# A change to a kernel

A Trainium2 kernel in Tile for eight cores. Each change is traced through the code before it is run; then its result is given, and at the end why.

## The inputs

From the reference program:

~~~python
kernel_name = 'mk_sandwich_d1_jaxref_r4_3758f4'
_drawn_inputs = setup_float32
def setup_float32(seed: int=0):
    np.random.seed(seed)
    _w = jnp.asarray
    def _L0_attn_setup():
        import jax, jax.numpy as jnp
        import numpy as np
        H_HEADS = 16
        SEG = 64
        EPS = 1e-06
        key = jax.random.key(0)
        ks = jax.random.split(key, 6)
        B, T, D = (2, 1024, 256)
        sc = 1.0 / np.sqrt(D)
        return {'x': jax.random.normal(ks[0], (B, T, D), jnp.float32), 'norm_w': jnp.ones((D,), jnp.float32), 'Wq': jax.random.normal(ks[1], (D, D), jnp.float32) * sc, 'Wk': jax.random.normal(ks[2], (D, D), jnp.float32) * sc, 'Wv': jax.random.normal(ks[3], (D, D), jnp.float32) * sc, 'Wo': jax.random.normal(ks[4], (D, D), jnp.float32) * sc, 'Wu': jax.random.normal(ks[5], (D, D), jnp.float32) * sc}
    _L0_attn_in = _L0_attn_setup()
    def _L0_ffn_setup():
        import jax, jax.numpy as jnp
        import numpy as np
        H = 256
        I = 256
        E = 16
        K = 4
        LIMIT = 7.0
        ALPHA = 1.702
        EPS = 1e-05
        key = jax.random.key(0)
        ks = jax.random.split(key, 8)
        x = jax.random.normal(ks[0], (2, 128, H), dtype=jnp.float32)
        norm_scale = jnp.ones((H,), dtype=jnp.float32)
        wg = jax.random.normal(ks[1], (H, E), dtype=jnp.float32) * 0.02
        bg = jax.random.normal(ks[2], (E,), dtype=jnp.float32) * 0.02
        w1 = jax.random.normal(ks[3], (E, H, 2 * I), dtype=jnp.float32) * 0.02
        b1 = jax.random.normal(ks[4], (E, 2 * I), dtype=jnp.float32) * 0.02
        w2 = jax.random.normal(ks[5], (E, I, H), dtype=jnp.float32) * 0.02
        b2 = jax.random.normal(ks[6], (E, H), dtype=jnp.float32) * 0.02
        return {'x': x, 'norm_scale': norm_scale, 'wg': wg, 'bg': bg, 'w1': w1, 'b1': b1, 'w2': w2, 'b2': b2}
    _L0_ffn_in = _L0_ffn_setup()
    _d = {'L0_attn_x': _L0_attn_in['x'], 'L0_attn_norm_w': _L0_attn_in['norm_w'], 'L0_attn_Wq': _L0_attn_in['Wq'], 'L0_attn_Wk': _L0_attn_in['Wk'], 'L0_attn_Wv': _L0_attn_in['Wv'], 'L0_attn_Wo': _L0_attn_in['Wo'], 'L0_attn_Wu': _L0_attn_in['Wu'], 'L0_ffn_norm_scale': _L0_ffn_in['norm_scale'], 'L0_ffn_wg': _L0_ffn_in['wg'], 'L0_ffn_bg': _L0_ffn_in['bg'], 'L0_ffn_w1': _L0_ffn_in['w1'], 'L0_ffn_b1': _L0_ffn_in['b1'], 'L0_ffn_w2': _L0_ffn_in['w2'], 'L0_ffn_b2': _L0_ffn_in['b2']}
    _x0 = _d['L0_attn_x']
    _d['L0_attn_x'] = jax.random.normal(jax.random.fold_in(jax.random.key(0), 1), (2, 2048, 256), dtype=_x0.dtype)
    del _x0
    return _d
def setup_float32(seed=0):
    import zlib
    import numpy as np
    out = dict(_drawn_inputs(seed))
    spreads = {'L0_attn_norm_w': (1.0, 0.2), 'L0_ffn_norm_scale': (1.0, 0.6)}
    factors = {'L0_attn_Wu': 4.224,
     'L0_ffn_wg': 4.835,
     'L0_ffn_bg': 8.0,
     'L0_ffn_w1': 4.676,
     'L0_ffn_b1': 8.0,
     'L0_ffn_w2': 4.537,
     'L0_ffn_b2': 26.988}
    for name, (base, spread) in spreads.items():
        noise = np.random.default_rng([zlib.crc32(name.encode()), seed]).standard_normal(out[name].shape)
        drawn = base * np.exp(spread * noise) if base else spread * noise
        out[name] = jnp.asarray(drawn.astype(out[name].dtype))
    for name, factor in factors.items():
        out[name] = (out[name] * factor).astype(out[name].dtype)
    return out
def setup_inputs():
    return {k: jnp.asarray(v).astype(jnp.bfloat16) for k, v in setup_float32(0).items()}
~~~

## The kernel

This version passes the check below. Parts that the changes do not touch are left out, as marked.

~~~python
import math
import ml_dtypes
import numpy as np
import concourse.bass as bass
from concourse import mybir
BF = mybir.dt.bfloat16
F32 = mybir.dt.float32
A = mybir.ActivationFunctionType
O = mybir.AluOpType
X = mybir.AxisListType.X
G8 = [list(range(8))]
BIG = 1.0e30
ALPHA = 1.702
# ... lines 14 to 19 stand in the diff
    p = np.arange(128)
    ident = np.eye(128)
    tri = (p[:, None] <= p[None, :]).astype(np.float32)
    sel8 = (p[:, None] // 16 == np.arange(8)[None, :]).astype(np.float32)
    seg = (p[:, None] // 64 == np.arange(2)[None, :]).astype(np.float32) / 64.0
    par = ((p[:, None] // 16) % 2).astype(np.float32)
    m34 = np.concatenate([np.repeat(1 - par, 17, axis=1), np.repeat(par, 17, axis=1)], axis=1)
    cb = np.concatenate([ident, tri, sel8, seg, m34], axis=1).astype(ml_dtypes.bfloat16)
    same = (p[:, None] // 64) == (p[None, :] // 64)
    mcur = ((p[None, :] <= p[:, None]) & same) / ((p[:, None] % 64 + 1) * 16.0)
    nh = np.full((128, 4), -0.5)
    d0 = np.ones((128, 32))
    eps = np.tile(np.array([[1e-5, 1e-5 * 1e-6, 1e-5 * 1e-5]]), (128, 1))
    cf = np.concatenate([mcur, 1 - par, par, nh, d0, eps], axis=1).astype(np.float32)
    tab = np.zeros((8, 128, 128), np.float32)
    tb = np.zeros((8, 128, 20), np.float32)
    n = np.arange(32)
    for c in range(8):
        q = c % 4
        for t in range(4):
# ... lines 40 to 46 left out
def kernel(tc, ins, outs):
    nc = tc.nc
    V, S, P, T, D = nc.vector, nc.scalar, nc.gpsimd, nc.tensor, nc.sync
# ... lines 50 to 55 left out
    gt_d = [nc.dram_tensor("gate_rows%d" % c, [16, 128 * len(ch)], BF) for c, ch in enumerate(CHUNKS)]
# ... lines 57 to 59 left out
        tc.add_manual_dep(i.ins, w.ins.name, mybir.DependencyInfo(mybir.DependencyClass.Sync, mybir.DependencyReason.DATA), reason="later")
    with tc.sbuf_pool(name="sb", bufs=1) as sb, tc.psum_pool(name="ps", bufs=6) as pp, tc.psum_pool(name="pc", bufs=1) as pcc:
        def t_(shape, dt, name, bufs=None, tag=None):
# ... lines 63 to 80 left out
        D.dma_start(out=x[0][:], in_=xv[0])
        S.dma_start(out=x[1][:], in_=xv[1])
        D.dma_start(out=cb[:], in_=cb_d[:, :])
        D.dma_start(out=cf[:], in_=cf_d[:, :])
# ... lines 85 to 88 left out
        ldw("k", S)
        ldw("v", D)
        nwr = t_([2, 128], BF, "nwr")
        S.dma_start(out=nwr[:], in_=ins["L0_attn_norm_w"].rearrange("(o p) -> o p", o=2))
        ldw("u", D)
        ldw("q", S)
        ldw("o", D)
        D.dma_start(out=tab[:], in_=tab_d[bass.ds(pid, 1)].rearrange("a p f -> (a p) f"))
        D.dma_start(out=tbb[:], in_=tb_d[bass.ds(pid, 1)].rearrange("a p f -> (a p) f"))
# ... lines 98 to 118 left out
        bb = t_([128, 32], F32, "bb")
        P.memset(one1[:], 1.0)
# ... lines 121 to 163 left out
        at = [t_([128, 16, 128], BF, "at%d" % j, bufs=4, tag="at4") for j in range(4)]
        Sb = t_([128, 32, 34], BF, "Sb")
        STr = t_([128, 2, 4, 128], BF, "STr")
        STz = t_([32, 2, 128], BF, "STz")
        pre = t_([128, 4, 2, 17], BF, "pre")
        stt = [t_([128, 2, 8, 17], BF, "stt%d" % j) for j in range(4)]
        rdn = [t_([128, 16], F32, "rdn%d" % j) for j in range(4)]
        NC = len(CHUNKS)
        CW_ = [len(ch) for ch in CHUNKS]
        NW = [128 * w for w in CW_]
        def tc_(f, dt, name):
            return [t_(f(w), dt, name + str(c)) for c, w in enumerate(CW_)]
        att = t_([128, 4, 256], BF, "att")
        x1 = t_([128, 4, 256], F32, "xres")
        x1c = t_([128, 4, 256], F32, "x1c")
        yb = t_([128, 4, 256], BF, "yb")
        ob = t_([128, 4, 256], BF, "ob")
        attT = tc_(lambda w: [128, 2, 128 * w], BF, "attT")
        hl = tc_(lambda w: [128, 2, w, 256], BF, "hl")
        hiT = tc_(lambda w: [128, 2, 128 * w], BF, "hiT")
# ... lines 184 to 189 stand in the diff
        mv4 = tc_(lambda w: [128, w, 2], F32, "mv4")
        r2 = tc_(lambda w: [128, w], F32, "r2")
        r3 = tc_(lambda w: [128, 2, w], F32, "r3")
        r4 = tc_(lambda w: [128, w], F32, "r4")
        sh = tc_(lambda w: [128, w], F32, "sh")
        lg = tc_(lambda w: [128, w, 16], F32, "lg")
        t8 = tc_(lambda w: [128, w, 8], F32, "t8")
        rmx = tc_(lambda w: [128, w], F32, "rmx")
        rep = tc_(lambda w: [128, w, 16], F32, "rep")
        ex = tc_(lambda w: [128, w, 16], F32, "ex")
        en = tc_(lambda w: [128, w, 16], F32, "en")
        gs = tc_(lambda w: [128, w], F32, "gs")
        zw = t_([128, 512], BF, "zw")
        one_f = t_([1, 1], F32, "one_f")
        trib = tri.unsqueeze(1).to_broadcast([128, 4, 128])
        hidx = {}
        for half in range(2):
            for pr in range(2):
                for g in range(4):
                    hidx[half * 8 + g * 2 + pr] = g * 4 + half * 2 + pr
# ... lines 210 to 218 stand in the diff
        boost = [0.0]
        def task(alts, r="", w="", c="", new="", pri=None, lat=0.0):
            tasks.append(dict(bst=boost[0], alts=alts, r=r.split(), w=w.split(), c=c.split(), new=new.split(), pri=pri, lat=lat, i=len(tasks)))
            for k in c.split():
                left[k] = left.get(k, 0) + 1
            return tasks[-1]
        def t1(e, d, fn, **kw):
            return task([(e, d, fn)], **kw)
        def B(key):
            if key not in tl:
                tl[key] = pf(key)
            return tl[key]
        def Bb(key):
            if key not in tl:
                tl[key] = pb(key)
            return tl[key]
        def N(key, shape, dt, tag):
            if key not in tl:
                tl[key] = t_(shape, dt, key, bufs=CAP[tag], tag=tag)
            return tl[key]
        def H(key):
            if key not in tl:
                tl[key] = pcc.tile([128, 2, 256], F32, name=key, tag="acc%d" % (int(key[-1]) % 2))
            return tl[key]
# ... lines 243 to 249 left out
        def copy2(dst, src, da, dd):
            return [("D", dd, lambda: V.tensor_copy(dst(), src())), ("A", da, lambda: S.copy(dst(), src()))]
        def rsq(dst, var, pairs, name, w):
            tmp = t_([128, len(pairs), w], F32, name)
            def f1():
                for i, (eps, scale) in enumerate(pairs):
                    V.tensor_scalar(tmp[:, i], var, scale, eps, op0=O.mult, op1=O.add)
            def f2():
                P.tensor_tensor(dst, tmp[:].rearrange("p a b -> p (a b)"), nhalf[:, 0:w * len(pairs)], op=O.pow)
# ... lines 259 to 270 left out
        def norm(s, dst, k, name):
            def f():
                for j in range(2):
                    V.tensor_scalar(dst[s][:, j], x[s][:, j], mv1[s][:, j, 0:1], r1[s][:, k, j:j + 1], op0=O.subtract, op1=O.mult)
            t1("D", 0.56, f, r="r1%d x%d" % (s, s), w=name + str(s))
        def transp(s, src, dst, name, rk, wk, pri=None, f=FA, w=2):
            def mm():
                p_ = Bb(name)
# ... lines 279 to 281 left out
            t1("E", pe(256 * w, 2 * w, f), mm, r=rk + " cb", w="b:" + name, new="b:" + name)
            task(copy2(lambda: fl(dst), lambda: Bb(name)[:, 0:256 * w], 0.04 + 0.22 * w, 0.07 + 0.13 * w), r="b:" + name, w=wk)
        t1("P", 0.5, lambda: P.memset(zw[:], 0.0), w="zw")
        def tblload():
            P.memset(one_f[:], 0.0)
        t1("P", 0.1, tblload, w="one_f")
        t1("A", 1.4, lambda: S.activation(one_f[:], one_f[:], A.Exp), w="one_f")
        def memva():
            for s in range(2):
                P.memset(va[s][:, :, :, 16:17], 1.0)
        t1("P", 0.3, memva, w="va1")
# ... lines 293 to 295 left out
        t1("E", 2.56, warm, r="zw", new="b:warm", w="b:warm")
# ... lines 297 to 299 left out
        t1("D", 0.9, getpid, w="b4", pri=500)
        for s in range(2):
# ... lines 302 to 307 left out
            t1("P", 0.98, f2, r="t1%d cf" % s, w="r1%d" % s)
        def nwt():
            T.transpose(Bb("pnw")[:, 0:2], nwr[:], ident[0:2, 0:2])
        t1("E", 0.1, nwt, r="nwr cb", w="b:pnw", new="b:pnw")
        t1("A", 0.1, lambda: S.copy(nw[:], Bb("pnw")[:, 0:2]), r="b:pnw", w="nw")
        def wtr(key, w, off, stride):
            for o in range(2):
                for dh in range(2):
                    c = off + dh * stride + o * 128
                    T.transpose(Bb(key)[:, c:c + 128], wn[w][:, o, dh * 128:dh * 128 + 128], ident)
        t1("E", 0.4, lambda: wtr("pwk", "k", 0, 512), r="wk cb", c="b:pwk", new="b:pwk")
        t1("E", 0.4, lambda: wtr("pwk", "v", 256, 512), r="wv cb", c="b:pwk")
        for dh in range(2):
            t1("A", 0.57, lambda dh=dh: S.activation(wkvT[:, dh].rearrange("p a b -> p (a b)"), Bb("pwk")[:, dh * 512:dh * 512 + 512], A.Copy, scale=nw[:, dh:dh + 1]), r="b:pwk nw", w="wkvT%d" % dh)
# ... lines 322 to 329 left out
        def kv_act(j):
            e_ = N("e%d" % j, [128, 256], F32, "e")
            S.activation(e_[:], B("kv%d" % j)[:, 0:256], A.Relu, scale=-1.0)
            S.activation(e_[:], e_[:], A.Exp, scale=-1.0)
        for j in range(4):
            s, jj = j // 2, j % 2
            t1("E", 0.5, lambda j=j: kv_mm(j), r="xnT%d wkvT0 wkvT1" % s, w="b:kv%d" % j, new="b:kv%d" % j)
            t1("A", 0.7, lambda j=j: kv_act(j), r="b:kv%d" % j, w="e:%d" % j, new="e:%d" % j)
            task(copy2(lambda s=s, jj=jj: va[s][:, jj, :, 0:16], lambda j=j: B("kv%d" % j)[:, 256:512].rearrange("p (h v) -> p h v", h=16), 0.45, 0.33), r="b:kv%d va1" % j, w="va%d" % (10 + j))
            t1("D", 0.34, lambda s=s, jj=jj, j=j: V.scalar_tensor_tensor(pk[s][:, jj], B("kv%d" % j)[:, 0:256], 0.0, tl["e%d" % j][:], op0=O.max, op1=O.add), r="b:kv%d e:%d" % (j, j), w="pk%d" % j)
# ... lines 340 to 347 left out
        t1("E", 0.25, pm1, r="a0 a1 cb", w="b:pm", new="b:pm")
        task(copy2(lambda: mT[:].rearrange("p a b -> p (a b)"), lambda: B("pm")[:, 0:16], 0.1, 0.08), r="b:pm", w="mT")
        t1("E", 0.1, pm2, r="mT wu", w="b:pm")
        task(copy2(lambda: vm[:].rearrange("p a b -> p (a b)"), lambda: B("pm")[:, 16:32], 0.1, 0.08), r="b:pm", w="vm")
        gates = {}
        def gather(dst, src, key):
            with tc.collective(replica_groups=G8, shared_outs=[dst[:]], sems=1) as cc:
                (recv,) = cc.sems
                inc = cc.remote_dma_broadcast_einops(dst[:], src, remote_sem=recv, repeat="R p f -> S p R f")
                gates[key] = cc.wait_inc(recv, inc, acquire=[dst[:]])
        t1("P", 0.1, lambda: gather(agm, vm[:].rearrange("p a b -> p (a b)"), "m"), r="vm", w="agm", lat=2.0)
# ... lines 359 to 366 left out
        for j in range(4):
            t1("E", 0.3, lambda j=j: s_mm(j), r="pk%d va%d" % (j, 10 + j), c="b:pS0 b:pS1", new="b:pS0 b:pS1" if j == 0 else "")
        pv = lambda b: B("pS%d" % b)[:, 0:272].rearrange("p (a c) -> p a c", c=34)
        def s_a():
            for q in range(2):
                S.activation(tmpS[1][:, :, 17 * q:17 * q + 17], pv(1)[:, :, 17 * q:17 * q + 17], A.Copy, scale=par[q])
        def s_b(b):
            tv = tmpS[b][:].rearrange("p (j a) c -> p j a c", a=2)
            V.tensor_tensor(Sm[:, :, b], tv[:, :, :, 0:17], tv[:, :, :, 17:34], op=O.add)
        t1("D", 0.35, lambda: V.tensor_tensor(tmpS[0][:], pv(0), m34.unsqueeze(1).to_broadcast([128, 8, 34]), op=O.mult), r="b:pS0", w="tmpS0")
        t1("A", 0.55, s_a, r="b:pS1", w="tmpS1")
# ... lines 378 to 383 left out
        t1("P", 0.1, gs_, r="Sm0 Sm1", w="ags", lat=4.2)
        t1("E", 0.4, lambda: wtr("pwq", "q", 0, 256), r="wq cb", w="b:pwq", new="b:pwq")
        def wqs():
            for dh in range(2):
                S.activation(wqT[:, dh], Bb("pwq")[:, dh * 256:dh * 256 + 256], A.Copy, scale=nw[:, dh:dh + 1])
        def wqd():
            for dh in range(2):
                V.tensor_scalar(wqT[:, dh], Bb("pwq")[:, dh * 256:dh * 256 + 256], nw[:, dh:dh + 1], None, op0=O.mult)
        task([("A", 0.72, wqs), ("D", 0.52, wqd)], r="b:pwq nw", w="wqT")
        t1("E", 0.4, lambda: wtr("pwo", "o", 0, 256), r="wo cb", w="b:pwo", new="b:pwo")
        task(copy2(lambda: woT[:].rearrange("p a b -> p (a b)"), lambda: Bb("pwo")[:, 0:512], 0.48, 0.33), r="b:pwo", w="woT")
# ... lines 395 to 398 left out
        def q_act(s):
            rq = N("rq%d" % s, [128, 512], F32, "rq")
            S.activation(rq[:], B("pq%d" % s)[:], A.Relu, scale=-1.0)
            S.activation(rq[:], rq[:], A.Exp, scale=-1.0)
# ... lines 403 to 410 left out
        def cur_el(s):
            pcm = t_([128, 2, 128], F32, "pcm%d" % s, bufs=1, tag="pcm")
            V.tensor_tensor(pcm[:], B("psc%d" % s)[:, 0:256].rearrange("p (j s) -> p j s", j=2), mcur.unsqueeze(1).to_broadcast([128, 2, 128]), op=O.mult)
            V.tensor_reduce(scw[s][:, :, 32], pcm[:], axis=X, op=O.add)
# ... lines 415 to 419 left out
        def sm_el(s):
            V.scalar_tensor_tensor(scw[s][:, :, 0:32], B("psd%d" % s)[:, 0:64].rearrange("p (j n) -> p j n", j=2), 1.0 / 16.0, tab[:, s * 64:s * 64 + 64].rearrange("p (j n) -> p j n", j=2), op0=O.mult, op1=O.add)
            V.tensor_reduce(smx[s][:], scw[s][:], axis=X, op=O.max, negate=True)
        def sm_exp(s):
            for jj in range(2):
                S.activation(scw[s][:, jj], scw[s][:, jj], A.Exp, bias=smx[s][:, jj:jj + 1], accum_out=sms[s][:, jj:jj + 1])
        def sm_scan(s):
            for jj in range(2):
                V.tensor_tensor_scan(Gs[s][:, jj], d0, scw[s][:, jj, 31::-1], 0.0, op0=O.mult, op1=O.add)
            V.reciprocal(sms[s][:], sms[s][:])
            for jj in range(2):
                V.tensor_scalar(Gr[s][:, jj], Gs[s][:, jj, ::-1].unsqueeze(1).to_broadcast([128, 4, 32]), sms[s][:, jj:jj + 1], None, op0=O.mult)
        def sm_gc(s):
            V.tensor_tensor(gc[:, 2 * s:2 * s + 2], scw[s][:, :, 32], sms[s][:], op=O.mult)
            V.tensor_tensor(srg[s][:], r1[s][:, 1], gc[:, 2 * s:2 * s + 2], op=O.mult)
        def g_mm(s):
            for jj in range(2):
                T.transpose(Bb("pG%d" % s)[:, jj * 128:jj * 128 + 128], Gr[s][:, jj].rearrange("p r n -> p (r n)"), ident)
        def agf(s, jj, E_):
            E_.tensor_scalar(ag[:, 2 * s + jj], x[s][:, jj], mv1[s][:, jj, 0:1], srg[s][:, jj:jj + 1], op0=O.subtract, op1=O.mult)
        t1("D", 0.1, lambda: V.tensor_copy(vma[:], agm[:, bass.ds(reg["b4"], 4), :]), r="agm b4", w="vma")
        t1("D", 0.4, lambda: V.tensor_copy(Sb[:].rearrange("p n f -> p (n f)").rearrange("p (c f) -> p c f", c=4), ags[:, bass.ds(reg["b4"], 4), :]), r="ags b4", w="Sb")
        for s in range(2):
            S_ = str(s)
            transp(s, lambda s=s: a[s], aT[s], "paT" + S_, "a" + S_, "aT" + S_)
            t1("E", 0.7, lambda s=s: w_mm(s), r="wu aT" + S_, w="b:pwT" + S_, new="b:pwT" + S_)
            task(copy2(lambda s=s: fl(wT[s]), lambda s=s: B("pwT%d" % s)[:], 0.48, 0.6), r="b:pwT" + S_, w="wT" + S_)
            t1("E", 0.35, lambda s=s: cur_mm(s), r="aT%d wT%d" % (s, s), w="b:psc" + S_, new="b:psc" + S_)
            t1("D", 0.8, lambda s=s: cur_el(s), r="cf b:psc" + S_, w="scu" + S_)
            t1("E", 0.12, lambda s=s: sm_mm(s), r="vma aT" + S_, w="b:psd" + S_, new="b:psd" + S_)
            t1("D", 0.42, lambda s=s: sm_el(s), r="tab b:psd%d scu%d" % (s, s), w="scw%d smx%d" % (s, s))
            t1("A", 0.62, lambda s=s: sm_exp(s), r="smx" + S_, w="scw%d sms%d" % (s, s))
            t1("D", 0.85, lambda s=s: sm_scan(s), r="cf scw" + S_, w="sms%d Gr%d" % (s, s))
            t1("E", 0.2, lambda s=s: g_mm(s), r="Gr" + S_, w="b:pG" + S_, new="b:pG" + S_)
            task(copy2(lambda s=s: GT[:, s * 256:s * 256 + 256], lambda s=s: Bb("pG%d" % s)[:, 0:256], 0.26, 0.2), r="b:pG" + S_, w="GT" + S_)
            t1("D", 0.3, lambda s=s: sm_gc(s), r="scw%d sms%d r1%d" % (s, s, s), w="gc%d" % s)
            for jj in range(2):
                task([("D", 0.26, lambda s=s, jj=jj: agf(s, jj, V)), ("P", 1.19, lambda s=s, jj=jj: agf(s, jj, P))], r="gc%d" % s, w="ag%d" % (2 * s + jj))
            t1("E", 0.6, lambda s=s: q_mm(s), r="wqT xnT" + S_, w="b:pq" + S_, new="b:pq" + S_)
            t1("A", 1.15, lambda s=s: q_act(s), r="b:pq" + S_, w="rq:" + S_, new="rq:" + S_)
            t1("D", 0.6, lambda s=s: V.scalar_tensor_tensor(pqT[:, :, s * 256:s * 256 + 256], B("pq%d" % s)[:].rearrange("p (a b) -> p a b", a=2), 0.0, tl["rq%d" % s][:].rearrange("p (a b) -> p a b", a=2), op0=O.max, op1=O.add), r="b:pq%d rq:%d" % (s, s), w="pqT" + S_)
            def pkt_mm(s=s):
                for jj in range(2):
                    for h in range(2):
                        T.transpose(Bb("pkp%d" % s)[:, h * 256 + jj * 128:h * 256 + jj * 128 + 128], pk[s][:, jj, h * 128:h * 128 + 128], ident)
            t1("E", 0.35, pkt_mm, r="pk%d pk%d" % (2 * s, 2 * s + 1), w="b:pkp" + S_, new="b:pkp" + S_)
            for i in range(2):
                task([("A", 0.57, lambda s=s, i=i: S.activation(pkT[i][:, :, s * 256:s * 256 + 256], Bb("pkp%d" % s)[:, 0:512].rearrange("p (a b) -> p a b", a=2), A.Copy, scale=par[i])),
                      ("D", 0.39, lambda s=s, i=i: V.tensor_scalar(pkT[i][:, :, s * 256:s * 256 + 256], Bb("pkp%d" % s)[:, 0:512].rearrange("p (a b) -> p a b", a=2), par[i], None, op0=O.mult))], r="cf b:pkp" + S_, w="pkT%d%d" % (s, i))
        mode = {}
        def item(key, d, src, other, rk, wk):
            def fv():
                mode[key] = "V"
                V.tensor_tensor(d(), src(), other, op=O.mult)
            def fa():
                S.copy(d(), src())
            def f2(E_):
                E_.tensor_tensor(d(), d(), other, op=O.mult)
            t = task([("D", 0.6, fv, VB), ("A", 0.48, fa)], r=rk, w="mid:" + key)
            t["item"] = key
            t = task([("D", 0.35, lambda: f2(V), DB), ("P", 1.11, lambda: f2(P))], r="mid:" + key, w=wk)
            t["item2"] = key
        def intra_mm(j, gp):
            for g in (2 * gp, 2 * gp + 1):
                p_ = B("pi%d%d" % (j, g))
                for half in range(2):
                    for pr in range(2):
                        c = half * 2 + pr
                        T.matmul(p_[:, c * 128:c * 128 + 128], pkT[pr][32 * g:32 * g + 32, half, j * 128:j * 128 + 128],
# ... lines 489 to 502 left out
        for half in range(2):
            t1("E", 0.5, lambda half=half: states_mm(half), r="Sb cb", w="b:pT%d" % half, new="b:pT%d" % half)
            task(copy2(lambda half=half: STr[:, half], lambda half=half: B("pT%d" % half)[:].rearrange("p (a b) -> p a b", a=4), 0.48, 0.6), r="b:pT%d" % half, w="STr%d" % half)
        t1("E", 0.15, statez_mm, r="Sb cb", w="b:pz", new="b:pz")
        task(copy2(lambda: STz[:].rearrange("p a b -> p (a b)"), lambda: B("pz")[0:32, 0:256], 0.26, 0.35), r="b:pz", w="STz")
        t1("E", 0.4, prefix_mm, r="STr0 STr1 STz tab", w="b:ppre", new="b:ppre")
        for half in range(2):
            task(copy2(lambda half=half: pre[:, :, half, 0:16].rearrange("p j (g v) -> p v g j", g=4), lambda half=half: B("ppre")[:, half * 68:half * 68 + 64].rearrange("p (v g j) -> p v g j", v=4, g=4), 0.12, 0.13), r="b:ppre", w="pre%d" % half)
        t1("D", 0.08, lambda: V.tensor_copy(pre[:, :, :, 16].rearrange("p j a -> p a j"), B("ppre")[:, 0:136].rearrange("p (a c) -> p a c", a=2)[:, :, 64:68]), r="b:ppre", w="pre2")
        def sttf(j, E_):
            E_.tensor_tensor(stt[j][:], pre[:, j].unsqueeze(2).to_broadcast([128, 2, 8, 17]), sel8.unsqueeze(1).unsqueeze(3).to_broadcast([128, 2, 8, 17]), op=O.mult)
        for j in range(4):
            task([("D", 0.35, lambda j=j: sttf(j, V)), ("P", 0.65, lambda j=j: sttf(j, P))], r="pre0 pre1 pre2", w="stt%d" % j)
# ... lines 516 to 524 left out
        def av_el(j):
            avv = B("av%d" % j)[:, 0:272].rearrange("p (h v) -> p h v", v=17)
            V.tensor_scalar(rdn[j][:], avv[:, :, 16], 1e-6, None, op0=O.add)
            V.reciprocal(rdn[j][:], rdn[j][:])
            V.scalar_tensor_tensor(att[:, j].rearrange("p (h v) -> p h v", h=16), avv[:, :, 0:16], gc[:, j:j + 1], rdn[j][:].unsqueeze(2).to_broadcast([128, 16, 16]), op0=O.mult, op1=O.mult)
# ... lines 530 to 543 left out
        def prod(c, half, vp, gp):
            return N("prod%d%d%d%d" % (c, half, vp, gp), [128, 2, 512], BF, "prod")
        def m_sel(c, half, vp, gp):
# ... lines 547 to 549 left out
            for k in range(2):
                vg = 2 * gp + k
                for i in range(nv):
                    v = vg * 4 + vp * nv + i
                    for jj in range(w):
                        T.matmul(H("hr%d" % c)[:, jj, half * 128 + v:half * 128 + 128:16], prod(c, half, vp, gp)[:, k, i * NW[c] + jj * 128:i * NW[c] + jj * 128 + 128], sel8, start=False, stop=(fin and k == 1 and i == nv - 1 and jj == w - 1))
        def attention(c):
            S_ = str(c)
# ... lines 558 to 560 left out
            hs = sorted(set(j // 2 for j in CHUNKS[c]))
            pqk = " ".join("pqT%d" % q for q in hs)
            gtk = " ".join("GT%d" % q for q in hs)
            for j in CHUNKS[c]:
                q = j // 2
                for gp in range(2):
                    ks = ["pi%d%d" % (j, 2 * gp + k) for k in range(2)]
                    t1("E", 0.4, lambda j=j, gp=gp: intra_mm(j, gp), r="pkT%d0 pkT%d1 pqT%d" % (q, q, q), w=" ".join("b:" + k for k in ks), new=" ".join("b:" + k for k in ks))
# ... lines 569 to 572 left out
            for half in range(2):
                for vp in range(w):
                    for gp in range(2):
                        pk_ = "prod:%d%d%d%d" % (c, half, vp, gp)
                        ks = ["m%d%d%d%d" % (c, half, vp, 2 * gp + k) for k in range(2)]
                        t1("E", 0.3, lambda half=half, vp=vp, gp=gp: m_mm(c, half, vp, gp), r="STr%d %s" % (half, gtk), w=" ".join("b:" + k for k in ks), new=" ".join("b:" + k for k in ks) + " " + pk_, c=pk_)
                        for k in range(2):
                            item(ks[k], lambda half=half, vp=vp, gp=gp, k=k: prod(c, half, vp, gp)[:, k].rearrange("p (a t) -> p a t", a=nv), lambda q=ks[k]: B(q)[:].rearrange("p (a t) -> p a t", a=nv),
                                 pqT[:, half, t0:t0 + NW[c]].unsqueeze(1).to_broadcast([128, nv, NW[c]]), pqk + " b:" + ks[k], pk_ + "/" + str(k))
                        t1("E", 0.25, lambda half=half, vp=vp, gp=gp: m_sel(c, half, vp, gp), r=pk_ + "/0 " + pk_ + "/1 " + pk_, c="H%d" % c)
            for j in CHUNKS[c]:
                t1("E", 0.7, lambda j=j: av_mm(j), r=" ".join("at%d%d" % (j, g) for g in range(4)) + " stt%d pqT%d va%d" % (j, j // 2, 10 + j), w="b:av%d" % j, new="b:av%d" % j)
# ... lines 585 to 587 left out
        def chain(c):
            S_ = str(c)
# ... lines 590 to 601 left out
            t1("P", 0.3 + 0.18 * w, f2, r="t2" + S_, w="r2" + S_)
            g3 = bn(lambda: X1, mv3[s], "l3" + S_, w)
            f3, f4 = rsq(r3[s][:].rearrange("p a b -> p (a b)"), mv3[s][:, :, 1], [(1e-10, 1.0 + 1e-5), (1e-5, 1.0)], "t3" + S_, w)
            def a2():
                for jj in range(w):
                    j = t0 + jj
                    V.scalar_tensor_tensor(X1[:, jj], H("hr" + S_)[:, jj], r2[s][:, jj:jj + 1], x[j // 2][:, j % 2], op0=O.mult, op1=O.add)
# ... lines 609 to 611 left out
            t1("P", 0.3 + 0.34 * w, f4, r="t3" + S_, w="r3" + S_)
            def a3():
                xc = N("xc" + S_, [128, 2, 256], F32, "xc")
                for jj in range(w):
                    V.scalar_tensor_tensor(xc[:, jj], X1[:, jj], mv3[s][:, jj, 0:1], nsb[:], op0=O.subtract, op1=O.mult)
            t1("D", 0.4 * w, a3, r="x1%d nsb" % s, w="xc:" + S_, new="xc:" + S_)
            for jj in range(w):
                t1("A", 0.4, lambda jj=jj: S.activation(hl[s][:, 0, jj], tl["xc" + S_][:, jj], A.Copy, scale=r3[s][:, 0, jj:jj + 1]), r="xc:%d r3%d" % (s, s), w="hi%d%d" % (s, jj))
                t1("D", 0.4, lambda jj=jj: V.scalar_tensor_tensor(hl[s][:, 1, jj], tl["xc" + S_][:, jj], r3[s][:, 0, jj:jj + 1], hl[s][:, 0, jj], op0=O.mult, op1=O.subtract), r="xc:%d r3%d hi%d%d" % (s, s, s, jj), w="lo%d%d" % (s, jj))
# ... lines 621 to 630 left out
            t1("E", 0.15 * w, lambda: rt(0), r="hiT%d wg bgr" % s, w="b:plg0" + S_, new="b:plg0" + S_)
            t1("D", 0.1, lambda: V.tensor_copy(en[s][:], B("plg0" + S_)[:, 0:16 * w].rearrange("p (j e) -> p j e", j=w)), r="b:plg0" + S_, w="en" + S_)
            t1("E", 0.13 * w, lambda: rt(1), r="loT%d wg" % s, w="b:plg1" + S_, new="b:plg1" + S_)
            def tp1():
                V.tensor_tensor(lg[s][:], B("plg1" + S_)[:, 0:16 * w].rearrange("p (j e) -> p j e", j=w), en[s][:], op=O.add)
                for jj in range(w):
                    V.max(t8[s][:, jj], lg[s][:, jj])
                V.tensor_scalar(rmx[s][:], t8[s][:, :, 0], -0.5, None, op0=O.mult)
            def tp2():
                for jj in range(w):
                    S.activation(ex[s][:, jj], lg[s][:, jj], A.Tanh, bias=rmx[s][:, jj:jj + 1], scale=0.5)
            def tp3():
                V.memset(t8[s][:, :, 4:8], BIG)
                for jj in range(w):
                    V.match_replace(rep[s][:, jj], t8[s][:, jj], lg[s][:, jj], BIG)
            def tp4():
                V.tensor_scalar(en[s][:], ex[s][:], 1.0, None, op0=O.add)
                V.tensor_scalar(ex[s][:], ex[s][:], -1.0, 1.0, op0=O.mult, op1=O.add)
                V.scalar_tensor_tensor(en[s][:], rep[s][:], BIG, en[s][:], op0=O.is_equal, op1=O.mult)
                V.reciprocal(ex[s][:], ex[s][:])
                V.tensor_tensor(ex[s][:], en[s][:], ex[s][:], op=O.mult)
                V.tensor_reduce(gs[s][:], ex[s][:], axis=X, op=O.add)
                V.reciprocal(gs[s][:], gs[s][:])
                V.tensor_tensor(gtb[s][:], ex[s][:], gs[s][:].unsqueeze(2).to_broadcast([128, w, 16]), op=O.mult)
            t1("D", 0.7, tp1, r="b:plg1%d en%d" % (s, s), w="lg%d rmx%d" % (s, s))
            t1("A", 0.2 * w, tp2, r="lg%d rmx%d" % (s, s), w="exr%d" % s)
            t1("D", 0.35, tp3, r="lg%d" % s, w="rep%d" % s)
            t1("D", 1.55, tp4, r="rep%d exr%d en%d" % (s, s, s), w="gtb%d" % s)
            def gt_mm():
# ... lines 660 to 667 stand in the diff
            t1("E", 0.1 * w, gt_mm, r="gtb" + S_, w="b:pgt" + S_, new="b:pgt" + S_)
            t1("D", 0.2, gdma, r="b:pgt" + S_, w="gT" + S_)
            t1("X", 3.6, lambda: None, r="gT" + S_, w="gB%d" % s)
            t1("D", 0.08, lambda: V.tensor_tensor(sh[s][:], mv2[s][:, :, 0], r2[s][:], op=O.mult), r="r2%d" % s, w="sh%d" % s)
            for jj in range(w):
                t1("P", 1.19, lambda jj=jj: P.tensor_scalar(YB[:, jj], X1[:, jj], mv3[s][:, jj, 0:1], r3[s][:, 1, jj:jj + 1], op0=O.subtract, op1=O.mult), r="x1%d r3%d" % (s, s), w="yb%d%d" % (s, jj), pri=50)
            for jj in range(w):
                t1("P", 0.89, lambda jj=jj: P.tensor_scalar(XC[:, jj], X1[:, jj], sh[s][:, jj:jj + 1], None, op0=O.subtract), r="x1%d sh%d" % (s, s), w="x1c%d%d" % (s, jj), pri=12)
        TAIL = 10.0
        EX = 1.62
        def moe_begin(s):
            w = CW_[s]
            for jj in range(w):
                T.matmul(H("acc%d" % s)[:, jj], ident, yb[:, CHUNKS[s][0] + jj], start=(jj == 0), stop=False)
            for jj in range(w):
                T.matmul(H("acc%d" % s)[:, jj], gT[s][:, jj * 128:jj * 128 + 128], b2s[:], start=False, stop=False)
        def moe(s):
            first = [True]
            w = CW_[s]
            n_ = NW[s]
            p0 = TAIL + MB[s] + sum(8 * EX * q for q in CW_[s + 1:])
            ybk = " ".join("yb%d%d" % (s, q) for q in range(w))
            for e in range(16):
                n = "%d_%d" % (s, e)
                pr = p0 + (16 - e) * EX * w / 2
                def mm(q, h, e=e):
                    for c in range(2):
# ... lines 695 to 720 stand in the diff
                def sec(e=e, n=n):
                    if first[0]:
                        first[0] = False
                        moe_begin(s)
                    fin = last("Q%d" % s)
                    for jj in range(w):
                        for c in range(2):
# ... lines 728 to 743 stand in the diff
            S_ = str(s)
            w = CW_[s]
            t0 = CHUNKS[s][0]
            lastc = s == NC - 1
            g4 = bn(lambda: H("acc" + S_), mv4[s], "l4" + S_, w)
            f1, f2 = rsq(r4[s][:], mv4[s][:, :, 1], [(1e-5, 1.0)], "t4" + S_, w)
            def a1():
                g4()
                f1()
            pr = 9.0 + (40 if not lastc else 0)
            t1("D", 0.2 + 0.45 * w, a1, r="Q" + S_, w="t4" + S_, pri=pr)
            t1("P", 0.3 + 0.18 * w, f2, r="t4" + S_, w="r4" + S_, pri=pr)
            def fin():
                z = N("z" + S_, [128, 2, 256], F32, "xc")
                for jj in range(w):
                    V.tensor_scalar(z[:, jj], H("acc" + S_)[:, jj], mv4[s][:, jj, 0:1], r4[s][:, jj:jj + 1], op0=O.subtract, op1=O.mult)
                    V.tensor_tensor(ob[:, t0 + jj], z[:, jj], x1c[:, t0 + jj], op=O.add)
            t1("D", 0.7 * w, fin, r="Q%d r4%d %s" % (s, s, " ".join("x1c%d%d" % (s, q) for q in range(w))), w="ob%s BK%s" % (S_, S_), new="xc:z" + S_, c="xc:z" + S_, pri=pr)
            def send():
                ev = t_([128, 8, 256 * w], BF, "ev" + S_, bufs=1, tag="ev")
                gather(ev, ob[:, t0:t0 + w].rearrange("p j d -> p (j d)"), "o" + S_)
                for b in range(2):
                    for q in range(4):
                        D.dma_start(out=out[b, q * 512 + t0 * 128:q * 512 + (t0 + w) * 128].rearrange("(j p) d -> p j d", p=128), in_=ev[:, b * 4 + q].rearrange("p (j d) -> p j d", j=w))
            t1("P", 0.1, send, r="ob" + S_, pri=pr)
        def b1m():
            T.transpose(Bb("pb1")[:, 0:32], b1r[:, 0:256:2], ident[0:32, 0:32])
# ... lines 771 to 777 stand in the diff
            boost[0] = AB[c]
            attention(c)
            chain(c)
            boost[0] = 0.0
            if c > 0:
                moe(c - 1)
                tail(c - 1)
        moe(NC - 1)
        tail(NC - 1)
        for t in tasks:
            t["pred"] = {}
        lw, lr, lc, users = {}, {}, {}, {}
        for t in tasks:
            def dep(o):
                if o is not t:
                    t["pred"][o["i"]] = o
            for k in t["r"]:
                for o in lc.get(k, []):
                    dep(o)
                if k in lw:
# ... lines 798 to 805 left out
                    dep(lw[k])
                for o in lr.get(k, []) + lc.get(k, []):
                    dep(o)
            for k in t["r"]:
                lr.setdefault(k, []).append(t)
            for k in t["c"]:
                lc.setdefault(k, []).append(t)
            for k in t["w"]:
                lw[k], lr[k], lc[k] = t, [], []
            for k in set(q.split("/")[0] for q in t["r"] + t["w"] + t["c"]):
                if ":" in k:
                    users[k] = users.get(k, 0) + 1
        succ = {t["i"]: [] for t in tasks}
        for t in tasks:
            for o in t["pred"].values():
                succ[o["i"]].append(t)
        for t in reversed(tasks):
            bl = max([q["P"] for q in succ[t["i"]]] + [0.0]) + min(q[1] for q in t["alts"]) + 0.2 + t["lat"]
            t["P"] = t["pri"] if t["pri"] is not None else bl
            t["key"] = t["P"] + t["bst"]
# ... lines 826 to 831 stand in the diff
        modes = {}
        def ready_time(t, e):
            v = 9.7
            for k in t["r"]:
                v = max(v, avail.get(k, 0.0))
            for o in t["pred"].values():
                v = max(v, o["end"] + (0.1 if o["eng"] == e else 0.2) + o["lat"])
            return v
# ... lines 840 to 845 stand in the diff
                if len(cap[p_]) < q:
                    return None
                v = max(v, sorted(cap[p_])[q - 1] + 0.2)
            return v
        while rdy:
            best = None
            cands = []
            for t in rdy:
                alts = t["alts"]
                sl = slot_time(t)
                if t.get("item2") and modes[t["item2"]] == "D":
                    alts = [("N", 0.0, None)]
                opts = []
                for e, d, fn, *bias in alts:
                    if e in ("X", "N"):
                        st = ready_time(t, e)
                    else:
                        st = max(free[e], ready_time(t, e), sl or 0.0)
                    fin = st + d + (ADD if t.get("item") and e == "A" else 0.0) + (bias[0] if bias else 0.0)
                    opts.append((fin, st, e, d, fn))
# ... lines 866 to 868 left out
                    cands.append((st, t, e, d, fn, False))
                else:
                    cands.append((st, t, e, d, fn, True))
            ok = [c for c in cands if c[5]]
            if not ok:
                raise RuntimeError("no schedulable task")
            m = min(c[0] for c in ok)
            e0 = min(ok, key=lambda c: c[0])[2]
            pool = [c for c in ok if c[2] == e0 and c[0] <= m + 0.12]
            blocked = [c for c in cands if not c[5] and c[0] <= m + 0.12]
            if blocked and e0 == "E":
                bp = max(c[1]["key"] for c in blocked)
                keep = [c for c in pool if c[1]["key"] >= bp or not c[1]["new"]]
                if keep:
                    pool = keep
            st, t, e, d, fn, _ = max(pool, key=lambda c: (c[1]["key"], -c[1]["i"]))
            rdy.remove(t)
            t["eng"], t["start"], t["end"] = e, st, st + d
            if e in free:
                free[e] = st + d
# ... lines 889 to 894 stand in the diff
            for k in set(q.split("/")[0] for q in t["r"] + t["w"] + t["c"]):
                if ":" in k:
                    users[k] -= 1
                    lastuse[k] = max(lastuse.get(k, 0.0), t["end"])
                    if users[k] == 0 and k.split(":")[0] in CAP:
                        cap[k.split(":")[0]].append(lastuse[k])
            for q in succ[t["i"]]:
                npred[q["i"]] -= 1
                if npred[q["i"]] == 0:
                    rdy.append(q)
        order.sort(key=lambda q: (q[0], q[1]))
        load_moe(0, 2)
        with tc.manual_schedule(engines={mybir.EngineType.PE, mybir.EngineType.Activation, mybir.EngineType.DVE, mybir.EngineType.Pool}):
            for st, _, t, fn in order:
                if fn is not None:
                    fn()
~~~

## The check

Each version is built for the chip and then run in the instruction-level simulator with its race detector on. The run must end, and the outputs must be finite and agree with the reference within bounds. A version can fail by a data race, a semaphore race, a deadlock, NaN or inf, wrong values, a read of memory that it has not written, or a refusal by the build. The simulator fills memory that was never written with NaN and refuses most reads of bytes that still belong to an earlier tile. Tile gives a tile its slot at its first write; tiles of one tag take their slots in the order in which the code first writes them, while other ready work may be reordered; a deadlock over slots is found when the kernel is built.

## Change 1, to the kernel above

~~~diff
--- before.py
+++ after.py
@@ -14,6 +14,7 @@
 LIMIT = 7.0
 CHUNKS = ((0,), (1, 2), (3,))
 C7 = ALPHA * LIMIT / (1.0 + math.exp(-ALPHA * LIMIT))
+KB = C7 / (1.0 + LIMIT)
 def input_shard_spec():
     return {"L0_attn_x": ("core_a", ("core_b", "hbm"), None)}
 def _consts():
@@ -184,6 +185,7 @@
         loT = tc_(lambda w: [128, 2, 128 * w], BF, "loT")
         gtb = tc_(lambda w: [128, w, 16], BF, "gtb")
         gT = tc_(lambda w: [16, 128 * w], BF, "gT")
+        gU = tc_(lambda w: [16, 128 * w], BF, "gU")
         gB = tc_(lambda w: [128, 16, 128 * w], BF, "gB")
         mv2 = tc_(lambda w: [128, w, 2], F32, "mv2")
         mv3 = tc_(lambda w: [128, w, 2], F32, "mv3")
@@ -210,9 +212,9 @@
         def fl(t):
             return t[:].rearrange("p a b -> p (a b)")
         ENG = {"D": V, "A": S, "P": P}
-        LB, P1D, P2D, VB, DB, ADD = 0.3, 0.0, 1.0, 0.0, 0.5, 0.55
-        MB, AB, QB = (0.0, 0.0, 0.0), (0.0, 0.0, 0.0), 1.0
-        CAP = {"b": 6, "prod": 3, "sA": 4, "sB": 4, "sP": 8, "xc": 2, "rq": 2, "e": 2}
+        LB, P1D, P2D, VB, DB, ADD = 0.16, 0.7, 3.47, -0.13, 0.1, 0.2
+        MB, AB, QB = (4.5, 0.2, -0.7), (41.5, -3.3, -2.6), 11.6
+        CAP = {"b": 6, "prod": 3, "sA": 4, "sP": 8, "xc": 2, "rq": 2, "e": 2}
         tasks = []
         tl = {}
         left = {}
@@ -660,8 +662,9 @@
                 for jj in range(w):
                     T.transpose(Bb("pgt" + S_)[0:16, jj * 128:jj * 128 + 128], gtb[s][:, jj], ident)
             def gdma():
+                V.tensor_scalar(gU[s][:], Bb("pgt" + S_)[0:16, 0:128 * w], 1.0 / (ALPHA * KB), None, op0=O.mult)
                 V.tensor_copy(gT[s][:], Bb("pgt" + S_)[0:16, 0:128 * w])
-                D.dma_start(out=gt_d[s][:, :], in_=gT[s][:])
+                D.dma_start(out=gt_d[s][:, :], in_=gU[s][:])
                 for q in range(2 * w):
                     n = 16 // (2 * w)
                     D.dma_start(out=gB[s][:, n * q:n * q + n], in_=gt_d[s][n * q:n * q + n, :].partition_broadcast(128))
@@ -695,26 +698,23 @@
                         for k in range(2):
                             T.matmul(h[:, c * n_:c * n_ + n_], w1[:, e, k, c * 256 + q:c * 256 + 256:2], hiT[s][:, k], start=(k == 0), stop=(k == 1))
                 def silu(e=e, n=n):
-                    sA = N("sA" + n, [128, 512], BF, "sA")
+                    sA = N("sA" + n, [128, 1024], BF, "sA")
                     for c in range(2):
                         S.activation(sA[:, c * n_:c * n_ + n_], B("hA" + n)[:, c * n_:c * n_ + n_], A.Silu, bias=ba[:, e * 2 + c:e * 2 + c + 1], scale=ALPHA)
                 def lin_a(e=e, n=n):
-                    sB = N("sB" + n, [128, 512], BF, "sB")
+                    sB = N("sA" + n, [128, 1024], BF, "sA")[:, 2 * n_:4 * n_]
                     for c in range(2):
-                        S.activation(sB[:, c * n_:c * n_ + n_], B("hB" + n)[:, c * n_:c * n_ + n_], A.Identity, bias=bb[:, e * 2 + c:e * 2 + c + 1], scale=1.0 / ALPHA)
+                        S.activation(sB[:, c * n_:c * n_ + n_], B("hB" + n)[:, c * n_:c * n_ + n_], A.Identity, bias=bb[:, e * 2 + c:e * 2 + c + 1], scale=KB)
                 def lin_d(e=e, n=n):
-                    sB = N("sB" + n, [128, 512], BF, "sB")
+                    sB = N("sA" + n, [128, 1024], BF, "sA")[:, 2 * n_:4 * n_]
                     for c in range(2):
-                        V.tensor_scalar(sB[:, c * n_:c * n_ + n_], B("hB" + n)[:, c * n_:c * n_ + n_], 1.0 / ALPHA, bb[:, e * 2 + c:e * 2 + c + 1], op0=O.mult, op1=O.add)
-                def mina(n=n):
-                    sA = tl["sA" + n][:, 0:2 * n_]
-                    V.tensor_scalar(sA, sA, C7, None, op0=O.min)
-                def clip(n=n):
-                    sB = tl["sB" + n][:, 0:2 * n_]
-                    V.tensor_scalar(sB, sB, (1.0 - LIMIT) / ALPHA, (1.0 + LIMIT) / ALPHA, op0=O.max, op1=O.min)
+                        V.tensor_scalar(sB[:, c * n_:c * n_ + n_], B("hB" + n)[:, c * n_:c * n_ + n_], KB, bb[:, e * 2 + c:e * 2 + c + 1], op0=O.mult, op1=O.add)
+                def clamp(n=n):
+                    sA = tl["sA" + n][:, 0:4 * n_]
+                    V.tensor_scalar(sA, sA, KB * (1.0 - LIMIT), C7, op0=O.max, op1=O.min)
                 def p1(E_, n=n):
                     sP = N("sP" + n, [128, 512], BF, "sP")
-                    E_.tensor_tensor(sP[:, 0:2 * n_], tl["sA" + n][:, 0:2 * n_], tl["sB" + n][:, 0:2 * n_], op=O.mult)
+                    E_.tensor_tensor(sP[:, 0:2 * n_], tl["sA" + n][:, 0:2 * n_], tl["sA" + n][:, 2 * n_:4 * n_], op=O.mult)
                 def p2(E_, e=e, n=n):
                     sP = tl["sP" + n][:, 0:2 * n_].rearrange("p (c t) -> p c t", c=2)
                     E_.tensor_tensor(sP, sP, gB[s][:, e].unsqueeze(1).to_broadcast([128, 2, n_]), op=O.mult)
@@ -728,16 +728,15 @@
                             T.matmul(H("acc%d" % s)[:, jj], tl["sP" + n][:, c * n_ + jj * 128:c * n_ + jj * 128 + 128], w2[:, e, c], start=False, stop=(fin and c == 1 and jj == w - 1))
                 dA = 0.30 + 0.22 * w
                 dD = 0.24 + 0.29 * w
-                dt = 0.06 + 0.07 * w
+                dt = 0.06 + 0.135 * w
                 dm = 0.07 + 0.14 * w
                 dp = 0.555 * w
                 t1("E", pe(512 * w, 4, FM), lambda mm=mm, n=n: mm(0, B("hA" + n)), r="W%d hiT%d" % (e, s), w="b:hA" + n, new="b:hA" + n, pri=pr)
-                t1("A", dA, silu, r="b:hA%s bab" % n, w="sA:" + n, new="sA:" + n, pri=pr)
-                t1("D", dt, mina, r="sA:" + n, w="sA:" + n, pri=pr)
+                t1("A", dA + (1.3 if s == 0 and e == 0 else 0.0), silu, r="b:hA%s bab" % n, w="sA:%s/0" % n, c="sA:" + n, new="sA:" + n, pri=pr)
                 t1("E", pe(512 * w, 4, FM), lambda mm=mm, n=n: mm(1, B("hB" + n)), r="W%d hiT%d" % (e, s), w="b:hB" + n, new="b:hB" + n, pri=pr - 0.1)
-                task([("A", dA, lin_a), ("D", dD, lin_d, LB)], r="b:hB%s bab" % n, w="sB:" + n, new="sB:" + n, pri=pr)
-                t1("D", dt, clip, r="sB:" + n, w="sB:" + n, pri=pr)
-                task([("D", dm, lambda p1=p1: p1(V), P1D), ("P", dp, lambda p1=p1: p1(P))], r="sA:%s sB:%s" % (n, n), w="sP:" + n, new="sP:" + n, pri=pr)
+                task([("A", dA, lin_a), ("D", dD, lin_d, LB)], r="b:hB%s bab" % n, w="sA:%s/1" % n, c="sA:" + n, new="sA:" + n, pri=pr)
+                t1("D", dt, clamp, r="sA:%s/0 sA:%s/1 sA:%s" % (n, n, n), w="sA:%s/2" % n, pri=pr)
+                task([("D", dm, lambda p1=p1: p1(V), P1D), ("P", dp, lambda p1=p1: p1(P))], r="sA:%s/2" % n, w="sP:" + n, new="sP:" + n, pri=pr)
                 task([("P", dp, lambda p2=p2: p2(P)), ("D", dm, lambda p2=p2: p2(V), P2D)], r="gB%d sP:%s" % (s, n), w="sP:" + n, pri=pr)
                 t1("E", pe(512 * w, 4, FM), sec, r="sP:%s %s gT%d x1%d" % (n, ybk, s, s), c="Q%d" % s, pri=pr + QB)
         def tail(s):
@@ -771,7 +770,7 @@
             T.transpose(Bb("pb1")[:, 32:64], b1r[:, 1:256:2], ident[0:32, 0:32])
         def b1e():
             V.tensor_scalar(ba[:], Bb("pb1")[:, 0:32], ALPHA, None, op0=O.mult)
-            V.tensor_scalar(bb[:], Bb("pb1")[:, 32:64], 1.0, 1.0 / ALPHA, op0=O.add, op1=O.mult)
+            V.tensor_scalar(bb[:], Bb("pb1")[:, 32:64], 1.0, KB, op0=O.add, op1=O.mult)
         t1("E", 0.15, b1m, r="b1r cb", w="b:pb1", new="b:pb1", pri=75)
         t1("D", 0.25, b1e, r="b:pb1", w="bab", pri=75)
         for c in range(NC):
@@ -826,6 +825,7 @@
         free = {"E": 9.7, "A": 9.7, "D": 9.7, "P": 9.7}
         cap = {k: [9.7] * v for k, v in CAP.items()}
         lastuse = {}
+        held = set()
         npred = {t["i"]: len(t["pred"]) for t in tasks}
         rdy = [t for t in tasks if not t["pred"]]
         order = []
@@ -840,6 +840,8 @@
         def slot_time(t):
             need, v = {}, 9.7
             for k in t["new"]:
+                if k in held:
+                    continue
                 p_ = k.split(":")[0]
                 need[p_] = need.get(p_, 0) + 1
             for p_, q in need.items():
@@ -889,6 +891,9 @@
             if t.get("item"):
                 modes[t["item"]] = e
             for k in t["new"]:
+                if k in held:
+                    continue
+                held.add(k)
                 cap[k.split(":")[0]].sort()
                 cap[k.split(":")[0]].pop(0)
             order.append((st, len(order), t, fn))
~~~

### Trace

1. Hunks in order.
- Line 14: new constant `KB = C7 / (1.0 + LIMIT)`.
- Line 184: new tiles `gU`, `[16, 128*w]` BF, one per chunk.
- Line 210: list-scheduler weights change; `CAP` loses "sB", keeps "sA": 4.
- Line 660: `gdma` writes `gU` as scaled gates and sends `gU` rather than `gT` to `gt_d`.
- Line 695: `sA` becomes `[128, 1024]` BF and holds both halves; tag "sB" goes; `mina` and `clip` become one `clamp`; `p1` reads both halves from `sA`.
- Line 728: task keys become `sA:n/0`, `/1`, `/2`, with `c="sA:"+n` on two tasks that both name it in `new`.
- Line 771: `bb` is scaled by `KB`.
- Lines 826 to 891: a `held` set makes a key take its slot only once.

2. Algebra. `C7 = ALPHA*7/(1+exp(-11.914))`, about 11.914. `KB` = 11.914/8, about 1.48924. The A half is silu(ALPHA*g), whose upper bound is C7. The old code took min(A, C7) and clipped B' = (u+1)/ALPHA to [-6/ALPHA, 8/ALPHA]. The product was A*B'*gate.

3. The new B half is KB*(u+1): `scale=KB` with bias `bb = (b+1)*KB`, provided `b1e` computes (b + 1.0)*KB, which `op0=O.add, op1=O.mult` does. Its upper bound is KB*8 = C7, the shared min. Its lower bound is KB*(1-7) = -6*KB = -8.935, the shared max. The product is A*KB*(u+1), and the old one was A*(u+1)/ALPHA. The ratio is KB*ALPHA, and `gU` multiplies by 1/(ALPHA*KB). This restores the value.

4. Does the max of -8.935 harm the A half? Silu is never below about -0.279, so the max never acts on it. The one clamp fits both halves.

5. Does the b2 term keep unscaled gates? `moe_begin` uses `gT[s]` against `b2s`, and `gT` is still `V.tensor_copy` of the PSUM gates. `gB` is loaded from `gt_d`, now from `gU`, and is used by `p2` only among the printed lines. Both scales are right. BF rounding of `gU` is a relative error like that of `gT`. The clamp bound in bf16 also rounds, about 11.914 to 11.9375 or 11.875, a relative error below 2^-8, as did the old bounds.

6. `gU` access. VectorE reads PSUM `pgt` at partitions 0 to 15 as bf16 and writes SBUF partitions 0 to 15. One PSUM input and an immediate scalar are legal. The DMA reads `gU` after the write; Tile orders semaphores by tile access. `gB` loads follow the `gt_d` store; whether the DRAM RAW edge is automatic or made by the line-59 helper, the `gt_d` store is still the same instruction position. The `gB` loads of `gdma` are unchanged context. No gap arises there.

7. Slices. For w=1, `n_`=128: A is 0:256, B is 256:512, clamp 0:512. For w=2, `n_`=256: A is 0:512, B is 512:1024, clamp 0:1024. The tile is 1024 wide. `sB = N(...)[:, 2*n_:4*n_]` is a view; then `sB[:, c*n_:c*n_+n_]` slices the view, c=0 and 1 giving 0:n_ and n_:2n_. With w=1 the tile's 512:1024 stays unwritten and unread. A tile of which a part is never written is harmless if not read.

8. Does slicing a tile give an object that can be sliced again? `tl["sA"+n][:, 0:2*n_]` was used as `sA` operand and `tl["sP"+n][:, 0:2*n_]` is `.rearrange`d in `p2`; `ag[...]`-like views are APs, and `pv(1)[:, :, 17*q:...]` slices an AP again. This closes on that line.

9. Tile identity. `N(key, shape, dt, tag)` memoises on "sA"+n. Whichever of silu, `lin_a`, `lin_d` comes first creates it. Chunk 0 and chunk 1 have distinct n (`"%d_%d"`). Shape 1024 is the same in all three calls. `CAP["sB"]` is no longer indexed by any printed N call.

10. Space. Old: 4 slots of sA and 4 of sB, each 1024 bytes per partition, 8192 in all. New: 4 slots of 2048 bytes, 8192. `gU` adds 256+512+256 bytes, 1024 per partition. The growth is small and the whole sum cannot be formed from the printed lines.

11. Dependency keys. Silu: w "sA:n/0", c "sA:n". Lin: w "sA:n/1", c "sA:n". Clamp reads /0, /1 and "sA:n". In the graph, reading k depends on all `lc[k]` contributors, so clamp follows both. `p1` reads /2, written by clamp. Do the two c tasks depend on one another? The `b:pS0` pattern has several c tasks with one reader, and c entries only append. Part of the code, lines 798 to 805, is left out; a dependency of a c task on `lr` readers or `lw` would find none earlier. The p1 read of /2 comes after the clamp write.

12. Slot accounting. `users` counts tasks by the base key `q.split("/")[0]`: silu, lin, clamp and p1 each count once through the set, 4 in all. Each decrements the same set on scheduling, so it reaches 0 after p1 and the slot returns. `new` names "sA:n" twice; the `held` set makes the second a no-op in both `slot_time` and the pop. One pop against one return for each key balances. Without it the cap would be popped twice, returning one.

13. Do other keys repeat in `new`? "b:pS0 b:pS1" is new only for j==0, `pwk` only in the first task. "prod" keys are new once per m_mm. "xc:z" and "xc:" differ by chunk. `held` never clears, but no key is reused after release on the printed lines: "e:j", "rq:s", "b:pi.." are unique by index.

14. Could `slot_time` order be violated by real slots? Tile gives slots at first write in code order. Order is sorted by start time, and the real issue follows it. A tile's first writer may be either silu or lin, on Activation or DVE. Is the first one popped the earlier in start order? The scheduler picks tasks greedily; silu may be picked first with a later start than lin on DVE. Then lin, a held key, gets no slot limit from `slot_time`: v stays 9.7, so its start may precede the slot's free time.

15. Trace this case. Silu for e takes the slot on A with start at or after slot free + 0.2. Lin on D needs hB only. If A is busy, silu's st is later than lin's possible st. Lin on D could start before silu, even before the previous owner's p1 ended in the model. In `order` sorted by start, lin would then first-write tile e before the releasing p1 of tile e-4 is emitted.

16. Would that deadlock? Lin's DVE instruction waits for a slot held by e-4. If that e-4 `p1` or its clamp is later on DVE's queue, and no other slot of the tag can come free, the in-order DVE blocks forever. How far can it occur? Selection takes the earliest start `m` within 0.12 among candidates, so choices are nearly in time order: silu was picked when its st was the smallest ready st to within 0.12. Its st included the slot free time, so lin of the same key, if ready then, had st on D at or above about m only if it was allowed. Before silu is picked, lin is not in `held` and is subject to the same slot limit.

17. After silu is picked at st, lin is evaluated with st = max(free, ready). If lin was ready before, its limit then was slot + 0.2, at most silu's st; now without it, lin could start at its ready time or D's free time, earlier than the slot. For that, D must be idle back to then. The slot itself comes free at the end of p1, on D or P. If the releasing p1 ran on D, `free["D"]` is at or past its end, so lin on D cannot precede it. If it ran on P, D may be idle earlier, and A is at silu's end.

18. When p1 ran on P, lin on D may be emitted before that p1's start only if lin's start is below p1's start. Even then p1's inputs, the e-4 clamp on D, lie earlier on D than lin, since D's free time is monotone. P's p1 then runs without needing later DVE work, unless P's own queue waits on later DVE tasks. P tasks ahead of that p1 start earlier and depend on tasks which ended earlier still in the model. So a blocked lin waits for a P task whose predecessors all start before that p1. A predecessor on D emitted after lin but before p1 could exist, such as a P queue's earlier entry needing a D task between. D tasks are scheduled in monotone order, and a D task in that window would have raised `free["D"]` past lin's start, as lin is picked later. So lin follows every such task. No cycle closes through D.

19. Tile's slot order is by first write in code order: a lin emitted before that p1 only requests a slot whose release is in later code. If the tile framework in manual order needs the earlier tile's last access traced before the slot is taken, this would be a build deadlock; tiles deps are by release, and the release is generated after all accessors. It requires P-run p1 and D idle earlier; `P1D` = 0.7 against dm 0.21 and dp 0.555 at w=1 makes P frequent there. With four slots the case also needs hB ready long before the slot; hB has priority just below hA and PSUM slots of six. The risk remains possible, not shown.

20. PSUM slot pressure. Tag "b" has six bufs, matched by `pp` with bufs=6, and accounting is unchanged. Changed weights only reorder tasks or choose among their `alts`; the scheduler models predecessors, so order stays topological. AB boost of 41.5 favours attention(0). A "no schedulable task" error would need every ready task to lack the free slots it asks for; the `blocked` rule and last-user accounting are as before and cannot be simulated on paper.

21. Accumulators. `H` shares "acc0" between chunks 0 and 2, with `tag="acc%d"`, two tags, and hr names too: hr0, acc0, hr2, acc2 all on acc0. The order is set by keys such as "BK" in `tail`; the "H"/"Q" dependencies are not altered, so reordering by new priorities stays within them. `moe_begin` runs on the first `sec` emitted, with `first` at emission time, and `last` likewise counts, so a changed sec order keeps start and stop right. `sec` reads gT, yb and x1 keys in every task.

22. Activation and clamp operands: `clamp` uses DVE in place in SBUF, exact same range, immediate scalars; `scale=KB` is an immediate. The Trainium skill's ScalarE page gives `out = func(scale * in + bias)`, matching. `p1` on GpSimd reads only SBUF, and its two halves start in the same partitions.

23. Weighing: values are consistent, widths fit, and the key graph orders both writers before clamp. The riskiest new access is lin writing `sA` under a held slot without a slot-time limit; step 18 closes the cycle through DVE by monotone `free["D"]`, leaving a small deadlock risk at build. The forecast is a pass.

Verdict before the run: it passes the check (chance of passing: 77 in 100).

### Result

The version passed the check.

## Why change 1 passed

A near version deadlocked:

~~~text
concourse.bass_interp.DeadlockException: Deadlock detected!
Tile sA0_11_1419 (needed by I-1420, InstActivation from kernel.py::707) is waiting for a slot of tag 'sA' of pool 'sb' (bufs=4); all of that tag's slots are held by sA0_10_1391, sA0_7_1343, sA0_8_1373, sA0_9_1379.
Tile hA0_13_1432 (needed by I-1433, InstMatmult from kernel.py::699) is waiting for a slot of tag 'b' of pool 'ps' (bufs=6); all of that tag's slots are held by hA0_10_1360, hA0_11_1394, hA0_12_1407, hA0_9_1336, hB0_11_1400, hB0_12_1422.
If the tiles on a line above must be live at the same time, raise bufs= for their tag or give some of them another tag.
[cut]
~~~

From that version to this one:

~~~diff
--- before.py
+++ after.py
@@ -735,5 +735,5 @@
                 t1("A", dA + (1.3 if s == 0 and e == 0 else 0.0), silu, r="b:hA%s bab" % n, w="sA:%s/0" % n, c="sA:" + n, new="sA:" + n, pri=pr)
                 t1("E", pe(512 * w, 4, FM), lambda mm=mm, n=n: mm(1, B("hB" + n)), r="W%d hiT%d" % (e, s), w="b:hB" + n, new="b:hB" + n, pri=pr - 0.1)
-                task([("A", dA, lin_a), ("D", dD, lin_d, LB)], r="b:hB%s bab" % n, w="sA:%s/1" % n, c="sA:" + n, pri=pr)
+                task([("A", dA, lin_a), ("D", dD, lin_d, LB)], r="b:hB%s bab" % n, w="sA:%s/1" % n, c="sA:" + n, new="sA:" + n, pri=pr)
                 t1("D", dt, clamp, r="sA:%s/0 sA:%s/1 sA:%s" % (n, n, n), w="sA:%s/2" % n, pri=pr)
                 task([("D", dm, lambda p1=p1: p1(V), P1D), ("P", dp, lambda p1=p1: p1(P))], r="sA:%s/2" % n, w="sP:" + n, new="sP:" + n, pri=pr)
@@ -826,4 +826,5 @@
         cap = {k: [9.7] * v for k, v in CAP.items()}
         lastuse = {}
+        held = set()
         npred = {t["i"]: len(t["pred"]) for t in tasks}
         rdy = [t for t in tasks if not t["pred"]]
@@ -840,4 +841,6 @@
             need, v = {}, 9.7
             for k in t["new"]:
+                if k in held:
+                    continue
                 p_ = k.split(":")[0]
                 need[p_] = need.get(p_, 0) + 1
@@ -889,4 +892,7 @@
                 modes[t["item"]] = e
             for k in t["new"]:
+                if k in held:
+                    continue
+                held.add(k)
                 cap[k.split(":")[0]].sort()
                 cap[k.split(":")[0]].pop(0)
~~~

The riskiest place was the shared tile of tag 'sA', whose slot is now taken by whichever of `silu`, `lin_a` or `lin_d` is emitted first. In the near version only the `silu` task carried `new="sA:" + n`. The linear task calls the same `N("sA" + n, ...)` but was scheduled without a slot check, so it could be emitted, and so first-write the tile, before the model had a slot for it.

The message fits. The tile `sA0_11` waits at an InstActivation, while all four slots are held by `sA0_10`, `sA0_7`, `sA0_8` and `sA0_9`; six 'b' slots are held as well, `hA0_11` and `hB0_11` among them. Line 707, counted from the hunk that starts at line 698, is the `S.activation` of `lin_a`, so the waiting first write is a linear task's. `hA0_9` and `hA0_10` are still held although `sA0_9` and `sA0_10` have slots, so `silu` had not finished for those experts and their linear tasks wrote the tiles first. Activation works in order, so a `silu` that stands behind the waiting `lin_a` cannot help to free them.

In the passing version both tasks list the key in `new`, so whichever is scheduled first must find a slot in `slot_time`. That one pops the slot and records the key with `held.add(k)`, and `if k in held: continue` exempts the second. The four users (`silu`, linear, `clamp`, `p1`) still return it once. The deciding rule comes from the code and the message: slots go at first write in emitted order, and the model must count them there.

On a chip. No chip run of this version is shown, and a pass in the simulator leaves that open.

The trace in hindsight. The forecast was right. Steps 12 and 14 to 18 decided it: they found both possible first writers and the `held` rule. Step 12 holds for this code; the near version has no second `new`, so there the slot was popped once, by `silu` alone. Step 18's "So lin follows every such task" rests on `free[e] = st + d`, which keeps the starts on one engine in the order of scheduling, and a `lin_a` scheduled after its `silu` is held back by `free["A"]` in the same way. Steps 14 to 18 treat only a `silu` scheduled first; they leave out the reverse case, in which the linear task is charged and the exempt `silu` may start before the modelled slot is free, so "No cycle closes through D" does not rule out every deadlock. Step 11 rested on left-out lines. The pass settles the doubts of steps 19 and 20 for this schedule only. Counts rechecked: 8192 bytes for the two tags sA and sB before and for the one tag sA after, `gU` 1024 bytes, four users of each key.

To carry over. When two tiles of a hand-scheduled kernel are merged into one with two possible first writers, check that the slot model charges the slot to whichever writer is scheduled first, and only once.
